# First half of the FFN input transposed by VectorE blocks and SBUF-to-SBUF DMAs instead of TensorE, with the overlapped FFN schedule moved to match

A Trainium2 kernel in Tile, reviewed for correctness before it was run.

## The reference

~~~python
import numpy as np
import jax
import jax.numpy as jnp
def _softmax(x, axis=-1):
    return jax.nn.softmax(x, axis=axis)
def _gelu(x):
    return jax.nn.gelu(x, approximate=True)
def _silu(x):
    return jax.nn.silu(x)
def _sigmoid(x):
    return jax.nn.sigmoid(x)
def _layernorm(x, axis=-1, eps=1e-05):
    m = jnp.mean(x, axis=axis, keepdims=True)
    v = jnp.var(x, axis=axis, keepdims=True)
    return (x - m) / jnp.sqrt(v + eps)
def _scatter_add(tgt, idx, src, axis=0):
    return tgt.at[idx].add(src)
def _segment_sum(src, seg, n):
    return jax.ops.segment_sum(src, seg, n)
kernel_name = 'mk_flamingo_gated_d1_seqx_r4_244abd'
def setup_inputs(seed: int=0):
    np.random.seed(seed)
    _w = jnp.asarray
    def _rec_inputs():
        import jax
        import jax.numpy as jnp
        _rk = jax.random.key(seed)
        x = -0.000125 + 0.9999 * jax.random.normal(jax.random.fold_in(_rk, 1), (4, 512, 512), jnp.float32)
        _lenS = 512 - jax.random.randint(jax.random.fold_in(_rk, 7), (4,), 0, max(1, 512 // 4) + 1, jnp.int32)
        _lenS2 = 512 - jax.random.randint(jax.random.fold_in(_rk, 8), (4,), 0, max(1, 512 // 4) + 1, jnp.int32)
        itok_BxS_13_99985 = jax.random.randint(jax.random.fold_in(_rk, 11), (4, 512), 13, 99986, jnp.int32)
        _ctx_2048P = jax.random.normal(jax.random.fold_in(_rk, 12), (4, 16, 512), jnp.float32)
        _ctx_2048c = jax.random.dirichlet(jax.random.fold_in(_rk, 512), 0.3 * jnp.ones((16,), jnp.float32), (4, 512))
        _ctx_2048t = jnp.einsum('bsk,bkd->bsd', _ctx_2048c, _ctx_2048P)
        _ctx_2048t = _ctx_2048t * jax.lax.rsqrt(jnp.mean(jnp.square(_ctx_2048t)) + 1e-12) * 0.953939
        ctx_2048 = 6.82029e-06 + 0.0200006 * (_ctx_2048t + 0.3 * jax.random.normal(jax.random.fold_in(_rk, 612), (4, 512, 512), jnp.float32))
        _g = jax.random.normal(jax.random.fold_in(_rk, 9001), (2, 1), jnp.float32)
        _g = jnp.sign(_g) * jnp.maximum(jnp.abs(_g), 1.0) + (_g == 0) * 1.0
        g_xattn = _g[0]
        g_ffn = _g[1]
        return (x, itok_BxS_13_99985, ctx_2048, g_xattn, g_ffn)
    x, itok_BxS_13_99985, ctx_2048, g_xattn, g_ffn = _rec_inputs()
    def _L0_xattn_setup():
        import jax, jax.numpy as jnp
        import numpy as np
        B, S, D = (4, 1024, 512)
        E = 4
        F = 2048 // E
        VOCAB = 25000
        key = jax.random.key(seed)
        k1, k2, k3, k4, k5 = jax.random.split(key, 5)
        hidden_states = jax.random.normal(k1, (B, S, D), dtype=jnp.float32)
        token_ids = jax.random.randint(k2, (B, S), 0, VOCAB, dtype=jnp.int64)
        Wg = jax.random.normal(k3, (E, F, D), dtype=jnp.float32) * 0.02
        Wu = jax.random.normal(k4, (E, F, D), dtype=jnp.float32) * 0.02
        Wd = jax.random.normal(k5, (E, D, F), dtype=jnp.float32) * 0.02
        return {'hidden_states': hidden_states, 'token_ids': token_ids, 'Wg': Wg, 'Wu': Wu, 'Wd': Wd}
    _L0_xattn_all = _L0_xattn_setup()
    _L0_xattn_in = {k: v for k, v in _L0_xattn_all.items() if k in ()}
    del _L0_xattn_all
    def _L0_ffn_setup():
        import jax, jax.numpy as jnp
        import numpy as np
        TOP_K = 2
        key = jax.random.key(seed)
        ks = jax.random.split(key, 5)
        B, S, D, INTER, E = (4, 512, 512, 512, 8)
        x = jax.random.normal(ks[0], (B, S, D), dtype=jnp.float32)
        w1 = jax.random.normal(ks[1], (INTER, D), dtype=jnp.float32) * (1.0 / np.sqrt(D))
        w3 = jax.random.normal(ks[2], (INTER, INTER), dtype=jnp.float32) * (1.0 / np.sqrt(INTER))
        w2 = jax.random.normal(ks[3], (D, INTER), dtype=jnp.float32) * (1.0 / np.sqrt(INTER))
        wr = jax.random.normal(ks[4], (E, D), dtype=jnp.float32) * (1.0 / np.sqrt(D))
        return {'x': x, 'w1': w1, 'w3': w3, 'w2': w2, 'wr': wr}
    _L0_ffn_all = _L0_ffn_setup()
    _L0_ffn_in = {k: v for k, v in _L0_ffn_all.items() if k in ('w1', 'w3', 'w2', 'wr')}
    del _L0_ffn_all
    return {'x': x, 'itok_BxS_13_99985': itok_BxS_13_99985, 'ctx_2048': ctx_2048, 'g_xattn': g_xattn, 'g_ffn': g_ffn, 'L0_ffn_w1': _L0_ffn_in['w1'], 'L0_ffn_w3': _L0_ffn_in['w3'], 'L0_ffn_w2': _L0_ffn_in['w2'], 'L0_ffn_wr': _L0_ffn_in['wr']}
def reference(x, itok_BxS_13_99985, ctx_2048, g_xattn, g_ffn, L0_ffn_w1, L0_ffn_w3, L0_ffn_w2, L0_ffn_wr):
    import jax
    import jax.numpy as jnp
    def _L0_xattn_ref(hidden_states, token_ids, Wg, Wu, Wd):
        import jax, jax.numpy as jnp
        import numpy as np
        B, S, D = (4, 1024, 512)
        E = 4
        F = 2048 // E
        VOCAB = 25000
        tokens_per_expert = VOCAB // E
        tid = jnp.clip(token_ids, 0, VOCAB - 1)
        expert_ids = jnp.minimum(tid // tokens_per_expert, E - 1)
        out = jnp.zeros_like(hidden_states)
        for e in range(E):
            g = jax.nn.silu(jnp.einsum('bsd,fd->bsf', hidden_states, Wg[e]))
            u = jnp.einsum('bsd,fd->bsf', hidden_states, Wu[e])
            y = jnp.einsum('bsf,df->bsd', g * u, Wd[e])
            out = jnp.where((expert_ids == e)[..., None], y, out)
        return out
    def _L0_ffn_ref(x, w1, w3, w2, wr):
        import jax, jax.numpy as jnp
        import numpy as np
        TOP_K = 2
        B, S, D = x.shape
        xr = x.reshape(-1, D)
        route_probs = jax.nn.softmax(xr @ wr.T, axis=-1)
        routes_k, indices_k = jax.lax.top_k(route_probs, TOP_K)
        gates = routes_k / jnp.sum(routes_k, axis=-1, keepdims=True)
        h = jax.nn.silu(xr @ w1.T)
        h = jax.nn.silu(h @ w3.T)
        h = h @ w2.T
        out = jnp.zeros_like(xr)
        for k in range(TOP_K):
            out = out.at[indices_k[:, k]].add(gates[:, k:k + 1] * h)
        return out.reshape(B, S, D)
    x = x + jnp.tanh(g_xattn[0]) * _L0_xattn_ref(_layernorm(x, axis=-1), itok_BxS_13_99985, ctx_2048, ctx_2048, ctx_2048)
    x = x + jnp.tanh(g_ffn[0]) * _L0_ffn_ref(_layernorm(x, axis=-1), L0_ffn_w1, L0_ffn_w3, L0_ffn_w2, L0_ffn_wr)
    return x
~~~

## The kernel before

This version passed the check below.

~~~python
from contextlib import ExitStack
import concourse.bass as bass
import concourse.tile as tile
from concourse import mybir
from concourse.masks import make_identity
from concourse._compat import with_exitstack
F32 = mybir.dt.float32
BF16 = mybir.dt.bfloat16
F16 = mybir.dt.float16
I32 = mybir.dt.int32
I16 = mybir.dt.int16
AF = mybir.ActivationFunctionType
ALU = mybir.AluOpType
AX = mybir.AxisListType
SP = mybir.EngineType.SP
ACT = mybir.EngineType.Activation
P = 128
EPS = 1e-5
BOUNDS = (6250.0, 12500.0, 18750.0)
@with_exitstack
def tile_gated_moe_ffn(
    ctx: ExitStack,
    tc: tile.TileContext,
    x: bass.AP,
    ids: bass.AP,
    ctxT: bass.AP,
    g_xattn: bass.AP,
    g_ffn: bass.AP,
    w1T: bass.AP,
    w3T: bass.AP,
    w2T: bass.AP,
    wrT: bass.AP,
    out: bass.AP,
):
    nc = tc.nc
    NT, D = x.shape
    E = ctxT.shape[0] // D
    NR = 8
    Q = wrT.shape[1]
    KC = D // P
    NJ = NT // P
    NP = NJ + 1
    NF = NJ - (E - 1)
    NC = 2 * ((NT - E * (2 * P - 1) + 2 * P - 1) // (2 * P))
    G = P // Q
    assert E == 4 and G == 4
    TB = 1024
    NB = NT // TB
    HB = TB // 2
    TT = HB // P
    assert NB == 2 and KC == 4
    const = ctx.enter_context(tc.tile_pool(name="const", bufs=1))
    MP = 6
    mp = ctx.enter_context(tc.tile_pool(name="mp", bufs=MP))
    xp = ctx.enter_context(tc.tile_pool(name="xp", bufs=6))
    work = ctx.enter_context(tc.tile_pool(name="work", bufs=3))
    small = ctx.enter_context(tc.tile_pool(name="small", bufs=4))
    ps_mm = ctx.enter_context(tc.tile_pool(name="ps_mm", bufs=2, space=bass.MemoryType.PSUM))
    ps_x = ctx.enter_context(tc.tile_pool(name="ps_x", bufs=2, space=bass.MemoryType.PSUM))
    ps_y = ctx.enter_context(tc.tile_pool(name="ps_y", bufs=1, space=bass.MemoryType.PSUM))
    ps_tp = ctx.enter_context(tc.tile_pool(name="ps_tp", bufs=2, space=bass.MemoryType.PSUM))
    ps_acc = ctx.enter_context(tc.tile_pool(name="ps_acc", bufs=1, space=bass.MemoryType.PSUM))
    positions = ExitStack()
    pos = positions.enter_context(tc.tile_pool(name="pos", bufs=1))
    on_the_way = {
        "lane", "atlane0", "atlane1", "atlane2", "passes", "what", "place", "over", "rank_in", "incl",
        "keep", "cum", "hot", "before", "later", "stepped", "behind", "ones", "place0", "number",
        "idt", "pad", "what0", "psum", "padded", "lanes", "inpass",
    }
    def ct_(shape, dtype, name):
        if name in on_the_way:
            return pos.tile(list(shape), dtype, tag=name, name=name)
        return const.tile(list(shape), dtype, tag=name, name=name)
    idt = ct_([P, NJ], I32, "idt")
    nc.sync.dma_start(idt, ids)
    gates = ct_([P, 2], F32, "gates")
    def load_w(src, name):
        w = ct_([P, KC, src.shape[1]], F32, name)
        nc.sync.dma_start(w, src.rearrange("(k p) f -> p k f", p=P))
        return w
    cum = ct_([P, E + 1, NJ], BF16, "cum")
    nc.vector.memset(cum[:, 0, :], 1.0)
    nc.vector.memset(cum[:, E, :], 0.0)
    ones = ct_([P, P], BF16, "ones")
    nc.vector.memset(ones, 1.0)
    keep = ct_([P, E, NJ], F32, "keep")
    nc.vector.memset(keep, 1.0)
    nc.vector.memset(keep[:, :, 0:1], 0.0)
    ones_f = ct_([P, 3 * E], F32, "ones_f")
    nc.vector.memset(ones_f, 1.0)
    extra = ct_([P, 3, E], F32, "extra")
    nc.vector.memset(extra[:, 0:2, :], 0.0)
    nc.vector.memset(extra[:, 2, :], float(Q - 1))
    whole = ct_([P, 3, E], I32, "whole")
    nc.vector.memset(whole[:, 0, :], -2 * P)
    nc.vector.memset(whole[:, 1, :], -P)
    nc.vector.memset(whole[:, 2, :], -Q)
    size = ct_([P, 4, E], I32, "size")
    nc.vector.memset(size[:, 0, :], 0)
    cut = ct_([P, 3 * E + 1], F32, "cut")
    nc.vector.memset(cut, 0.0)
    bounds = ct_([P, E - 1], F32, "bounds")
    for e in range(1, E):
        nc.vector.memset(bounds[:, e - 1 : e], BOUNDS[e - 1])
    NX = 3 * E - 1
    steps = ct_([P, NX], F32, "steps")
    nc.vector.memset(steps, float(D))
    for e in (E, 2 * E):
        nc.vector.memset(steps[:, e - 1 : e], float(-(E - 1) * D))
    before = ct_([P, P], BF16, "before")
    nc.gpsimd.memset(before, -1.0)
    nc.gpsimd.affine_select(
        out=before, in_=before, pattern=[[-1, P]], compare_op=ALU.is_ge,
        fill=0.0, base=0, channel_multiplier=1,
    )
    H = 6
    lane = ct_([P, P, H], I16, "lane")
    nc.gpsimd.iota(lane, pattern=[[1, P], [0, H]], base=0, channel_multiplier=0)
    passes = ct_([P, NP, NJ], I16, "passes")
    nc.gpsimd.iota(passes, pattern=[[P, NP], [0, NJ]], base=0, channel_multiplier=0)
    number = ct_([P, NJ], F16, "number")
    nc.gpsimd.iota(
        number, pattern=[[1, NJ]], base=1, channel_multiplier=NJ,
        allow_small_or_imprecise_dtypes=True,
    )
    NU = NF + (NP - NF) * G
    place0 = ct_([P, NU], F32, "place0")
    nc.gpsimd.iota(
        place0[:, 0:NF], pattern=[[P, NF]], base=0, channel_multiplier=0,
        allow_small_or_imprecise_dtypes=True,
    )
    nc.gpsimd.iota(
        place0[:, NF:NU], pattern=[[Q, NU - NF]], base=NF * P, channel_multiplier=0,
        allow_small_or_imprecise_dtypes=True,
    )
    ident = ct_([P, P], F32, "ident")
    make_identity(nc, ident)
    rank = ct_([P, TT, NR], F32, "rank")
    for e in range(NR):
        nc.gpsimd.memset(rank[:, :, e : e + 1], float(NR - e))
    tg = ct_([P, 2], F32, "tg")
    nc.scalar.activation(tg, ones_f[:, 0:2], AF.Silu)
    nc.vector.tensor_tensor(
        cum[:, 1:E, :],
        idt.unsqueeze(1).to_broadcast([P, E - 1, NJ]),
        bounds.unsqueeze(2).to_broadcast([P, E - 1, NJ]),
        ALU.is_ge,
    )
    hot = ct_([P, E, NJ], BF16, "hot")
    nc.vector.tensor_sub(hot, cum[:, 0:E, :], cum[:, 1 : E + 1, :])
    cnt = ps_mm.tile([P, 2, E, NJ], F32, tag="mm", name="cnt")
    nc.tensor.matmul(cnt[:, 0], ones, hot, start=True, stop=True)
    nc.tensor.matmul(cnt[:, 1], before, hot, start=True, stop=True)
    idle = ps_mm.tile([P, D], F32, tag="mm", name="idle")
    def busy(n):
        for _ in range(n):
            nc.tensor.matmul(idle, ones, ones.unsqueeze(1).to_broadcast([P, D // P, P]), start=True, stop=True)
    busy(10)
    incl = ct_([P, E, NJ], F32, "incl")
    nc.vector.tensor_tensor_scan(
        incl.rearrange("p e j -> p (e j)"),
        keep.rearrange("p e j -> p (e j)"),
        cnt[:, 0].rearrange("p e j -> p (e j)"),
        0.0, ALU.mult, ALU.add,
    )
    num = ct_([P, 3, E], I32, "num")
    nc.vector.tensor_tensor(
        num, incl[:, :, NJ - 1].unsqueeze(1).to_broadcast([P, 3, E]), extra, ALU.add
    )
    nc.vector.tensor_tensor(size[:, 1:4, :], num, whole, ALU.bitwise_and)
    alone = ct_([P, 3, E], I32, "alone")
    nc.vector.tensor_sub(alone, size[:, 1:4, :], size[:, 0:3, :])
    def wide(a):
        return a.unsqueeze(2).to_broadcast([P, E, NJ])
    rank_in = ct_([P, E, NJ], F32, "rank_in")
    nc.vector.tensor_add(rank_in, incl, cnt[:, 1])
    nc.vector.tensor_tensor_scan(
        cut[:, 1 : 3 * E + 1], ones_f, alone.rearrange("p h e -> p (h e)"), 0.0, ALU.mult, ALU.add
    )
    over = ct_([P, 2, E, NJ], F32, "over")
    nc.vector.tensor_tensor(
        over,
        rank_in.unsqueeze(1).to_broadcast([P, 2, E, NJ]),
        size[:, 1:3, :].unsqueeze(3).to_broadcast([P, 2, E, NJ]),
        ALU.is_ge,
    )
    jump = ct_([P, 2, E], F32, "jump")
    nc.vector.tensor_sub(
        jump.rearrange("p h e -> p (h e)"), cut[:, E : 3 * E], cut[:, 1 : 2 * E + 1]
    )
    place = ct_([P, E, NJ], F32, "place")
    nc.vector.tensor_tensor(place, rank_in, wide(cut[:, 0:E]), ALU.add)
    nc.vector.tensor_tensor(
        over, over, jump.unsqueeze(3).to_broadcast([P, 2, E, NJ]), ALU.mult
    )
    start = ct_([P, NX], F32, "start")
    nc.vector.scalar_tensor_tensor(start, cut[:, 1 : 3 * E], 0.0, steps, ALU.is_le, ALU.mult)
    nc.vector.tensor_add(place, place, over[:, 0])
    which0 = ct_([P, 1], I32, "which0")
    with nc.allow_low_precision("whole numbers below 4096"):
        nc.vector.tensor_reduce(which0, start, AX.X, ALU.add)
    nc.vector.tensor_add(place, place, over[:, 1])
    nc.vector.tensor_mul(place, place, hot)
    padded = ct_([P, NJ], I16, "padded")
    with nc.allow_low_precision("whole numbers below 4096"):
        nc.vector.tensor_reduce(padded, place.rearrange("p e j -> p j e"), AX.X, ALU.add)
    lanes = ct_([P, NJ], I16, "lanes")
    nc.vector.tensor_single_scalar(lanes, padded, P - 1, op=ALU.bitwise_and)
    inpass = ct_([P, NJ], I16, "inpass")
    nc.vector.tensor_single_scalar(inpass, padded, -P, op=ALU.bitwise_and)
    what0 = ct_([P, NJ], F16, "what0")
    nc.vector.scalar_tensor_tensor(what0, inpass, 0.0, number, ALU.is_equal, ALU.mult)
    at_lane = []
    for i, j in enumerate(range(0, NJ, H)):
        n = min(H, NJ - j)
        at = ct_([P, P, n], F16, f"atlane{i}")
        nc.vector.tensor_tensor(
            at,
            lane[:, :, 0:n],
            lanes[:, j : j + n].unsqueeze(1).to_broadcast([P, P, n]),
            ALU.is_equal,
        )
        at_lane.extend(at[:, :, k] for k in range(n))
    tok0 = ps_x.tile([P, 1], F32, tag="x", name="tok0")
    for j in range(NJ):
        nc.tensor.matmul(
            tok0, at_lane[j], what0[:, j : j + 1], start=(j == 0), stop=(j == NJ - 1)
        )
    busy(3)
    from_row0 = ct_([P, 1], I32, "from_row0")
    nc.vector.tensor_scalar(from_row0, tok0, -1.0, 0.0, ALU.add, ALU.max)
    what = ct_([P, NP, NJ], F16, "what")
    nc.vector.tensor_tensor(
        what, passes, inpass.unsqueeze(1).to_broadcast([P, NP, NJ]), ALU.is_equal
    )
    nc.vector.tensor_tensor(
        what, what, number.unsqueeze(1).to_broadcast([P, NP, NJ]), ALU.mult
    )
    tok = ps_x.tile([P, NP], F32, tag="x", name="tok")
    for j in range(NJ):
        nc.tensor.matmul(
            tok, at_lane[j], what[:, :, j], start=(j == 0), stop=(j == NJ - 1)
        )
    which = ct_([P, NU], I32, "which")
    later = ct_([P, 3 * E, NU], F32, "later")
    stepped = ct_([P, NX, NU], F32, "stepped")
    busy(10)
    from_row = ct_([P, NP], I32, "from_row")
    nc.vector.tensor_scalar(from_row, tok, -1.0, 0.0, ALU.add, ALU.max)
    nc.vector.tensor_tensor(
        later,
        place0.unsqueeze(1).to_broadcast([P, 3 * E, NU]),
        cut[:, 1 : 3 * E + 1].unsqueeze(2).to_broadcast([P, 3 * E, NU]),
        ALU.is_ge,
    )
    nc.vector.tensor_tensor(
        stepped,
        later[:, 0:NX],
        steps.unsqueeze(2).to_broadcast([P, NX, NU]),
        ALU.mult,
    )
    with nc.allow_low_precision("whole numbers below 4096"):
        nc.vector.tensor_reduce(which, stepped.rearrange("p e n -> p n e"), AX.X, ALU.add)
    first = ct_([P, NU - NF], I32, "first")
    to_row = ct_([P, NP], I32, "to_row")
    def row_tables():
        pad = ct_([P, NP], F32, "pad")
        nc.vector.tensor_scalar(pad, tok, 1.0, float(4 * NT), ALU.is_lt, ALU.mult)
        nc.vector.scalar_tensor_tensor(to_row, tok, -1.0, pad, ALU.add, ALU.add)
        pads = ct_([P, E], F32, "pads")
        nc.vector.tensor_sub(pads, size[:, 3, :], num[:, 0, :])
        behind = ct_([P, E, NU - NF], F32, "behind")
        nc.vector.tensor_tensor(
            behind,
            later[:, 2 * E : 3 * E, NF:NU],
            pads.unsqueeze(2).to_broadcast([P, E, NU - NF]),
            ALU.mult,
        )
        psum = ct_([P, NU - NF], F32, "psum")
        nc.vector.tensor_reduce(psum, behind.rearrange("p e n -> p n e"), AX.X, ALU.add)
        nc.vector.tensor_sub(psum, place0[:, NF:NU], psum)
        nc.vector.tensor_scalar(
            first, psum, float(-(NB - 1) * TB), float(TB), ALU.add, ALU.min
        )
    hT2 = [ct_([P, KC, TB + (Q if b == NB - 1 else 0)], F32, f"hT2_{b}") for b in range(NB)]
    s1 = ct_([P, KC, TB], F32, "s1")
    acc = ps_acc.tile([P, D], F32, tag="acc", name="acc")
    accT = ps_acc.tile([P, KC, NR], F32, tag="acc", name="accT")
    aT = ct_([P, KC, Q], F32, "aT")
    nc.gpsimd.memset(aT, 0.0)
    x_first = ct_([P, P], F32, "x_first")
    nc.gpsimd.memset(x_first, 0.0)
    def moments(xt, mv, name):
        st = small.tile([P, 6], F32, tag="st", name=f"st_{name}")
        nc.vector.bn_stats(st, xt)
        nc.vector.bn_aggr(mv, st)
    def inverse_roots(var, name):
        n = var.shape[1]
        v, r, q, w, rs = (
            small.tile([P, n], F32, tag=f"{t}{n}", name=f"{t}_{name}") for t in ("v", "r", "q", "w", "rs")
        )
        def square():
            if n == 1:
                nc.vector.scalar_tensor_tensor(q, r, v, r, ALU.mult, ALU.mult)
            else:
                nc.vector.tensor_mul(q, r, r)
                nc.vector.tensor_mul(q, q, v)
        nc.vector.tensor_scalar_add(v, var, EPS)
        nc.vector.tensor_scalar(
            r.bitcast(I32), v.bitcast(I32), -0.5, float(0x5F3759DF), ALU.mult, ALU.add
        )
        square()
        nc.vector.tensor_scalar(w, q, 0.375, -1.25, ALU.mult, ALU.add)
        nc.vector.tensor_mul(w, w, q)
        nc.vector.scalar_tensor_tensor(r, w, 1.875, r, ALU.add, ALU.mult)
        square()
        nc.vector.tensor_scalar(q, q, -0.5, 1.5, ALU.mult, ALU.add)
        nc.vector.tensor_mul(rs, r, q)
        return rs
    def transposed(h, name):
        tp = ps_tp.tile([P, KC * P], F32, tag="tp", name=f"tp_{name}")
        for k in range(KC):
            nc.tensor.transpose(tp[:, k * P : (k + 1) * P], h[:, k * P : (k + 1) * P], ident)
        return tp
    order = [0, 1, 2, 3, NF, 4, 5, 6, 7, NF + 1, 8, 9, NF + 2, 10, 11, NF + 3, 12]
    assert sorted(order) == list(range(NP))
    xs, x1s, mvs, rss, hs, hTs, gTs, gs, hs2, mats = {}, {}, {}, {}, {}, {}, {}, {}, {}, {}
    pairs = {}
    late = order[0:3]
    def gather(p):
        xt = xp.tile([P, D], F32, tag="x", name=f"x_{p}")
        nc.gpsimd.indirect_dma_start(
            out=xt,
            out_offset=None,
            in_=x,
            in_offset=bass.IndirectOffsetOnAxis(
                ap=from_row0
                if p == order[0]
                else (from_row if p in order[1:3] else rows_on)[:, p : p + 1],
                axis=0,
            ),
        )
        xs[p] = xt
    def pair_of(p):
        return small.tile([P, 2, 2], F32, tag="mvs", name=f"mvs_{p}")
    def normed(p, xt, mv, rs, name):
        h = work.tile([P, D], F32, tag="h", bufs=3, name=f"h_{name}{p}")
        if rs is None:
            nc.vector.tensor_scalar(h, xt, mv[:, 0:1], None, ALU.subtract)
        else:
            nc.vector.tensor_scalar(h, xt, mv[:, 0:1], rs, ALU.subtract, ALU.mult)
        return h
    def centre(p):
        hs[p] = normed(p, xs[p], mvs.pop(p), None if p in late else rss.pop(p), "a")
    def turn_in(p):
        tp = transposed(hs.pop(p), f"a{p}")
        hTs[p] = work.tile([P, KC * P], F32, tag="hT", bufs=2, name=f"hT_{p}")
        nc.scalar.copy(hTs[p], tp)
    def first_in(p):
        n = D // 2
        raw = work.tile([P, KC * P], F32, tag="h", bufs=3, name=f"raw_{p}")
        for i in range(2):
            tp = ps_tp.tile([P, n], F32, tag="tp", name=f"tp_a{p}_{i}")
            for k in range(n // P):
                c = i * n + k * P
                nc.tensor.transpose(tp[:, k * P : (k + 1) * P], xs[p][:, c : c + P], ident)
            nc.scalar.copy(raw[:, i * n : (i + 1) * n], tp)
        total = small.tile([P, 1], F32, tag="total", name="total")
        nc.vector.tensor_reduce(total, xs[p], AX.X, ALU.add)
        spread = ps_y.tile([P, P], F32, tag="y", name="spread")
        nc.tensor.matmul(spread, total.to_broadcast([P, P]), ident, start=True, stop=True)
        hTs[p] = work.tile([P, KC * P], F32, tag="hT", bufs=2, name=f"hT_{p}")
        for i in range(2):
            half = slice(i * n, (i + 1) * n)
            nc.vector.scalar_tensor_tensor(
                hTs[p][:, half].rearrange("p (k t) -> p k t", t=P),
                spread.unsqueeze(1).to_broadcast([P, n // P, P]),
                -1.0 / D,
                raw[:, half].rearrange("p (k t) -> p k t", t=P),
                ALU.mult,
                ALU.add,
            )
    units = []
    for p in order:
        if p >= NF:
            units.extend(((p,), NF + (p - NF) * G + i) for i in range(G))
        elif p >= NC:
            units.append(((p,), p))
        elif p % 2 == 0:
            units.append(((p, p + 1), p))
    loaded = []
    def load(n):
        for ps, i in units[len(loaded) : len(loaded) + n]:
            at = nc.values_load(
                look_up(i),
                engines=[SP],
                min_val=0,
                max_val=(E - 1) * D,
                skip_runtime_bounds_check_because="an expert's number, times D",
            )
            m = mp.tile([P, KC, D], F32, tag="m", name=f"m_{i}")
            nc.sync.dma_start(m, ctxT[bass.ds(at, D), :].rearrange("(k p) f -> p k f", p=P))
            for p in ps:
                mats.setdefault(p, []).append(m)
            loaded.append(i)
    def load_free(i):
        n = len(loaded)
        while n < len(units) and (
            n < MP or max(order.index(p) for p in units[n - MP][0]) < i
        ):
            n += 1
        load(n - len(loaded))
    def expert_product(out_ps, lhs, p, inside=None):
        n = P // len(mats[p])
        for k in range(KC):
            if k == KC - 1 and inside is not None:
                inside()
            for i, m in enumerate(mats[p]):
                nc.tensor.matmul(
                    out_ps[i * n : (i + 1) * n, :],
                    lhs[:, k * P + i * n : k * P + (i + 1) * n],
                    m[:, k, :],
                    start=(k == 0),
                    stop=(k == KC - 1),
                )
    def up(p, inside=None):
        z = ps_mm.tile([P, D], F32, tag="mm", name=f"z_{p}")
        hT = hTs.pop(p)
        turned = p < NF and p not in late
        if turned:
            for c in range(KC):
                for k in range(KC):
                    nc.tensor.matmul(
                        z[:, c * P : (c + 1) * P],
                        mats[p][0][:, k, c * P : (c + 1) * P],
                        hT[:, k * P : (k + 1) * P],
                        start=(k == 0),
                        stop=(k == KC - 1),
                    )
        else:
            expert_product(z, hT, p, inside)
        g = work.tile(
            [P, D], F32, tag="gT" if turned else "g", bufs=2 if turned else 1, name=f"g_{p}"
        )
        if p in late:
            rs = rss.pop(p)
            nc.scalar.activation(g, z, AF.Silu, scale=rs)
            nc.vector.scalar_tensor_tensor(g, z, rs, g, ALU.mult, ALU.mult)
        else:
            nc.scalar.activation(g, z, AF.Silu)
            nc.vector.tensor_mul(g, z, g)
        (gTs if turned else gs)[p] = g
    def turn_mid(p):
        if p not in gs:
            return
        tp = transposed(gs.pop(p), f"g{p}")
        gT = work.tile([P, KC * P], F32, tag="gT", bufs=2, name=f"gT_{p}")
        nc.scalar.copy(gT, tp)
        gTs[p] = gT
    def down(p):
        y = ps_mm.tile([P, D], F32, tag="mm", name=f"y_{p}")
        expert_product(y, gTs.pop(p), p)
        mats.pop(p)
        xt = xs.pop(p)
        nc.vector.scalar_tensor_tensor(xt, y, tg[:, 0:1], xt, ALU.mult, ALU.add)
        nc.gpsimd.indirect_dma_start(
            out=out,
            out_offset=bass.IndirectOffsetOnAxis(ap=to_row[:, p : p + 1], axis=0),
            in_=xt,
            in_offset=None,
            bounds_check=NT - 1,
            oob_is_err=False,
        )
        x1s[p] = xt
    def norms(p_in, p_out):
        xt = x1s.pop(p_out)
        mv = mvs[p_in] if p_in is not None else pair_of(p_out)[:, 1]
        both = pairs.pop(p_in) if p_in is not None else None
        if both is None:
            moments(xt, mv, f"f{p_out}")
            rs = inverse_roots(mv[:, 1:2], f"f{p_out}")
            hs2[p_out] = normed(p_out, xt, mv, rs, "f")
            return
        moments(xt, both[:, 0], f"f{p_out}")
        rs = inverse_roots(both[:, :, 1], f"f{p_out}")
        hs2[p_out] = normed(p_out, xt, both[:, 0], rs[:, 0:1], "f")
        rss[p_in] = rs[:, 1:2]
    def look_at(p):
        pairs[p] = pair_of(p)
        mvs[p] = pairs[p][:, 1]
        moments(xs[p], mvs[p], f"a{p}")
    def turn_out(p):
        tp = transposed(hs2.pop(p), f"f{p}").rearrange("p (k t) -> p k t", k=KC)
        if p < NF:
            b, t = divmod(p, TB // P)
            nc.scalar.copy(hT2[b][:, :, t * P : (t + 1) * P], tp)
            return
        for i in range(G):
            n = (p - NF) * G + i
            place = NF * P + n * Q - (NB - 1) * TB
            at = nc.values_load(
                first[0:1, n : n + 1],
                engines=[ACT],
                min_val=min(place - E * (Q - 1), TB),
                max_val=min(place, TB),
                skip_runtime_bounds_check_because="its place less at most E (Q - 1) pads, at most TB",
            )
            nc.scalar.copy(hT2[NB - 1][:, :, bass.ds(at, Q)], tp[:, :, i * Q : (i + 1) * Q])
    def route(b, lt):
        def st(name, shape=(P, TT, NR)):
            return small.tile(list(shape), F32, tag=name, name=f"{name}_{b}")
        def wide(a):
            return a.unsqueeze(2).to_broadcast([P, TT, NR])
        def first_max(src, i):
            mx = st(f"mx{i}", (P, TT))
            nc.vector.tensor_reduce(mx, src, AX.X, ALU.max)
            oh = st(f"oh{i}")
            nc.vector.tensor_tensor(oh, src, wide(mx), ALU.is_equal)
            nc.vector.tensor_mul(oh, oh, rank)
            rk = st(f"rk{i}", (P, TT))
            nc.vector.tensor_reduce(rk, oh, AX.X, ALU.max)
            nc.vector.tensor_tensor(oh, oh, wide(rk), ALU.is_equal)
            return mx, oh
        l1 = lt[:, :, 0:NR]
        m1, oh1 = first_max(l1, 1)
        l2 = st("l2")
        nc.vector.scalar_tensor_tensor(l2, oh1, -1e30, l1, ALU.mult, ALU.add)
        m2, oh2 = first_max(l2, 2)
        d = st("d", (P, TT))
        nc.vector.tensor_sub(d, m1, m2)
        yield
        half = st("half", (P, TT))
        nc.scalar.activation(half, d, AF.Tanh, scale=0.5)
        yield
        p1 = st("p1", (P, TT))
        nc.vector.tensor_scalar(p1, half, 0.5, 0.5, ALU.mult, ALU.add)
        p2 = st("p2", (P, TT))
        nc.vector.tensor_scalar(p2, half, -0.5, 0.5, ALU.mult, ALU.add)
        g = small.tile([P, TT, Q], F32, tag="g", bufs=4, name=f"g_{b}")
        nc.gpsimd.memset(g, 0.0)
        nc.vector.tensor_tensor(oh1, oh1, wide(p1), ALU.mult)
        nc.vector.tensor_tensor(oh2, oh2, wide(p2), ALU.mult)
        nc.vector.tensor_add(g[:, :, 0:NR], oh1, oh2)
        return g
    def sums_of_w1():
        h = D // 2
        a11, a12 = w1[:, 0:2, 0:h], w1[:, 2:4, 0:h]
        a21, a22 = w1[:, 0:2, h:D], w1[:, 2:4, h:D]
        ss = [ffp.tile([P, 2, h], F32, tag=f"S{i}", name=f"S{i}") for i in (1, 2, 4)]
        ss.insert(2, a21)
        w1_sums.extend((a11, a12, a22, ss))
        nc.vector.tensor_add(ss[0], a21, a22)
        yield
        nc.vector.tensor_sub(ss[1], ss[0], a11)
        yield
        nc.vector.tensor_sub(ss[2], a11, a21)
        yield
        nc.vector.tensor_sub(ss[3], a12, ss[1])
        yield
    def sums_of_w3():
        h = D // 2
        b11, b12 = w3[:, 0:2, 0:h], w3[:, 0:2, h:D]
        b21, b22 = w3[:, 2:4, 0:h], w3[:, 2:4, h:D]
        ts = [ffp.tile([P, 2, h], F32, tag=f"V{i}", name=f"V{i}") for i in range(1, 5)]
        w3_sums.extend((b11, b21, b22, ts))
        nc.vector.tensor_sub(ts[0], b12, b11)
        yield
        nc.vector.tensor_sub(ts[1], b22, ts[0])
        yield
        nc.vector.tensor_sub(ts[2], b22, b12)
        yield
        nc.vector.tensor_sub(ts[3], b21, ts[1])
        yield
    def sums_of_hT(b):
        lgs = [logits(b, half) for half in range(2)]
        b11, b12 = hT2[b][:, 0:2, 0:HB], hT2[b][:, 0:2, HB:TB]
        b21, b22 = hT2[b][:, 2:4, 0:HB], hT2[b][:, 2:4, HB:TB]
        ts = [ffp.tile([P, 2, HB], F32, tag=f"T{i}", name=f"T{i}_{b}") for i in (1, 2, 4)]
        ts.insert(2, b12)
        nc.vector.tensor_sub(ts[0], b12, b11)
        lts[b] = [turned(b, half, lg) for half, lg in enumerate(lgs)]
        nc.vector.tensor_sub(ts[1], b22, ts[0])
        nc.vector.tensor_sub(ts[2], b22, b12)
        nc.vector.tensor_sub(ts[3], b21, ts[1])
        return b11, b21, b22, ts
    def first_layer(b):
        a11, a12, a22, (sa1, sa2, sa3, sa4) = w1_sums
        b11, b21, b22, (t1, t2, t3, t4) = hT_sums[b]
        xs_, c1s, u2s, ys, c7s = {}, {}, {}, {}, {}
        late = []
        def product(out_ps, a, bb, c, start):
            for k in range(2):
                nc.tensor.matmul(
                    out_ps,
                    a[:, k, c * P : (c + 1) * P],
                    bb[:, k, :],
                    start=start and k == 0,
                    stop=k == 1,
                    skip_group_check=True,
                )
        def kept(ps, name, c):
            t = ffp.tile([P, HB], F32, tag=name, name=f"{name}_{b}_{c}")
            nc.scalar.copy(t, ps)
            return t
        def active(m, half, ps, other=None):
            to = s1[:, m, half * HB : (half + 1) * HB]
            if other is not None:
                nc.vector.tensor_add(to, ps, other)
                late.append(to)
            else:
                nc.scalar.activation(to, ps, AF.Silu)
        def catch_up():
            for to in late:
                nc.scalar.activation(to, to, AF.Silu)
            late.clear()
        def p1(c):
            xs_[c] = ps_x.tile([P, HB], F32, tag="x", name=f"X_{b}_{c}")
            product(xs_[c], a11, b11, c, True)
            c1s[c] = kept(xs_[c], "c1", c)
        def p2(c):
            z = ps_mm.tile([P, HB], F32, tag="mm", name=f"Z_{b}_{c}")
            product(z, a12, b21, c, True)
            active(c, 0, z, c1s.pop(c))
        def p6(c):
            product(xs_[c], sa2, t2, c, False)
            u2s[c] = kept(xs_[c], "u2", c)
        def p7(c):
            ys[c] = ps_y.tile([P, HB], F32, tag="y", name=f"Y_{b}_{c}")
            product(ys[c], sa3, t3, c, True)
            c7s[c] = kept(ys[c], "c7", c)
        def p5(c):
            product(xs_[c], sa1, t1, c, False)
            active(2 + c, 1, xs_[c], c7s.pop(c))
        def p4(c):
            product(ys[c], a22, t4, c, False)
            active(2 + c, 0, ys.pop(c), u2s.pop(c))
        def p3(c):
            product(xs_[c], sa4, b22, c, False)
            active(c, 1, xs_.pop(c))
        todo = [
            (p1, 0), (p2, 0), (p1, 1), (p2, 1), (p6, 0), (p7, 0), (p5, 0),
            (p4, 0), (p3, 0), (p6, 1), (p7, 1), (p5, 1), (p4, 1), (p3, 1),
        ]
        for i, (f, c) in enumerate(todo):
            f(c)
            if i % 2 == 1:
                yield
                catch_up()
    def logits(b, half):
        lg = ps_x.tile([P, P], F32, tag="x", name=f"lg_{b}_{half}")
        for k in range(KC):
            cols = hT2[b][:, k, half * HB : (half + 1) * HB].rearrange("p (t c) -> p t c", t=TT)
            for i in range(P // Q):
                nc.tensor.matmul(
                    lg[i * Q : (i + 1) * Q, :],
                    wr[:, k, :],
                    cols[:, :, i * Q : (i + 1) * Q],
                    start=(k == 0),
                    stop=(k == KC - 1),
                )
        return lg
    def turned(b, half, lg):
        lt = small.tile([P, TT, Q], F32, tag="lt", bufs=2, name=f"lt_{b}_{half}")
        nc.vector.transpose(lt.rearrange("p t q -> p (t q)"), lg)
        return lt
    def ffn(b):
        gs_ = []
        def routes():
            for half in range(2):
                gs_.append((yield from route(2 * b + half, lts[b][half])))
        looking = routes()
        for i, _ in enumerate(first_layer(b)):
            if i == 1:
                pay()
            if i > 1:
                next(looking, None)
            yield
        yield from coupled(b, 0, gs_)
        if b < NB - 1:
            yield from coupled(b, 2, gs_)
        else:
            yield from last_tiles(b, gs_)
    def gated(b, half, t, part=None):
        c0, n = (0, D) if part is None else (part * D // 2, D // 2)
        v = ps_mm.tile([P, n], F32, tag="mm", name=f"v_{b}_{half}_{t}_{c0}")
        for k in range(KC):
            nc.tensor.matmul(
                v,
                s1[:, k, half * HB + t * P : half * HB + (t + 1) * P],
                w3[:, k, c0 : c0 + n],
                start=(k == 0),
                stop=(k == KC - 1),
            )
        s2 = work.tile([P, n], F32, tag="s2", bufs=5, name=f"s2_{b}_{half}_{t}_{c0}")
        nc.scalar.activation(s2, v, AF.Silu)
        return s2
    def add(i, g, t, s2, start, stop):
        nc.tensor.matmul(
            acc[i * Q : (i + 1) * Q, :],
            g[:, t, :],
            s2,
            start=start,
            stop=stop,
            skip_group_check=True,
        )
    def pay():
        for a in owed:
            add(*a)
        owed.clear()
    def coupled(b, c0, gs_):
        n = D // 2
        b11, b21, b22, (t1, t2, t3, t4) = w3_sums
        cs = (c0, c0 + 1)
        a11s, a12s, a22s, sums = [], [], [], []
        for c in cs:
            lo, hi = slice(c * P, (c + 1) * P), slice(HB + c * P, HB + (c + 1) * P)
            a11, a12, a21, a22 = s1[:, 0:2, lo], s1[:, 2:4, lo], s1[:, 0:2, hi], s1[:, 2:4, hi]
            sa = [
                ffp.tile([P, 2, P], F32, tag=f"A{i}", bufs=2, name=f"A{i}_{b}_{c}")
                for i in (1, 2, 4)
            ]
            nc.vector.tensor_add(sa[0], a21, a22)
            nc.vector.tensor_sub(sa[1], sa[0], a11)
            sa.insert(2, a21)
            a11s.append(a11), a12s.append(a12), a22s.append(a22), sums.append(sa)
        for sa, a11, a12 in zip(sums, a11s, a12s):
            nc.vector.tensor_sub(sa[2], a11, sa[2])
            nc.vector.tensor_sub(sa[3], a12, sa[1])
        def product(to, a, bb, start):
            for k in range(2):
                nc.tensor.matmul(
                    to,
                    a[:, k, :],
                    bb[:, k, :],
                    start=start and k == 0,
                    stop=k == 1,
                    skip_group_check=True,
                )
        def keep_(name):
            return ffp.tile([P, 2, n], F32, tag=name, name=f"{name}_{b}_{c0}_v")
        def s2_tiles(half):
            return [
                work.tile([P, D], F32, tag="s2", bufs=5, name=f"s2_{b}_{half}_{c}") for c in cs
            ]
        xs_ = []
        c1 = keep_("c1")
        for i in range(2):
            xs_.append(ps_x.tile([P, n], F32, tag="x", name=f"X_{b}_{cs[i]}_v"))
            product(xs_[i], a11s[i], b11, True)
            nc.scalar.copy(c1[:, i, :], xs_[i])
        pay()
        lows = s2_tiles(0)
        z = ps_mm.tile([P, 2, n], F32, tag="mm", name=f"Z_{b}_{c0}_v")
        for i in range(2):
            product(z[:, i, :], a12s[i], b21, i == 0)
        for i in range(2):
            nc.vector.tensor_add(lows[i][:, 0:n], z[:, i, :], c1[:, i, :])
        yield
        u2, c7 = keep_("u2"), keep_("c7")
        for i in range(2):
            product(xs_[i], sums[i][1], t2, False)
            nc.scalar.copy(u2[:, i, :], xs_[i])
        y = ps_y.tile([P, 2, n], F32, tag="y", name=f"Y_{b}_{c0}_v")
        for i in range(2):
            product(y[:, i, :], sums[i][2], t3, i == 0)
        nc.scalar.copy(c7, y)
        for i in range(2):
            nc.scalar.activation(lows[i][:, 0:n], lows[i][:, 0:n], AF.Silu)
        yield
        highs = s2_tiles(1)
        for i in range(2):
            product(xs_[i], sums[i][0], t1, False)
            nc.vector.tensor_add(highs[i][:, n:D], xs_[i], c7[:, i, :])
        for i in range(2):
            product(y[:, i, :], a22s[i], t4, False)
        for i in range(2):
            nc.vector.tensor_add(highs[i][:, 0:n], y[:, i, :], u2[:, i, :])
        yield
        for i in range(2):
            product(xs_[i], sums[i][3], b22, False)
            nc.scalar.activation(lows[i][:, n:D], xs_[i], AF.Silu)
        for i in range(2):
            nc.scalar.activation(highs[i], highs[i], AF.Silu)
        first_, last_ = b == 0 and c0 == 0, b == NB - 1
        owed.extend((i, gs_[0], cs[i], lows[i], first_, False) for i in range(2))
        owed.extend((2 + i, gs_[1], cs[i], highs[i], first_, last_) for i in range(2))
        yield
    def last_tiles(b, gs_):
        g = gs_[1]
        def add_turned(t, k, s2):
            nc.tensor.matmul(
                accT[:, k, :],
                s2,
                g[:, t, 0:NR],
                start=(t == TT - 2 and k == 0),
                stop=(t == TT - 1 and k == KC - 1),
                skip_group_check=True,
            )
        s2s = [gated(b, 0, TT - 2)]
        pay()
        yield
        s2s.append(gated(b, 0, TT - 1))
        yield
        s2s.append(gated(b, 1, TT - 2))
        yield
        for i in range(2):
            add(i, gs_[0], TT - 2 + i, s2s[i], False, True)
        a = work.tile([P, D], F32, tag="g", bufs=1, name="a")
        nc.scalar.copy(a, acc)
        half0 = gated(b, 1, TT - 1, 0)
        for k in range(KC):
            add_turned(TT - 2, k, s2s[2][:, k * P : (k + 1) * P])
        tp = transposed(a, "sum")
        nc.vector.tensor_reduce(
            aT[:, :, 0:NR],
            tp.rearrange("p (k t q) -> p k q t", k=KC, t=TT)[:, :, 0:NR, :],
            AX.X,
            ALU.add,
        )
        def finish(i, s2):
            n = KC // 2
            for k in range(n):
                add_turned(TT - 1, i * n + k, s2[:, k * P : (k + 1) * P])
            ks = slice(i * n, (i + 1) * n)
            nc.vector.tensor_add(aT[:, ks, 0:NR], aT[:, ks, 0:NR], accT[:, ks, :])
        finish(0, half0)
        half1 = gated(b, 1, TT - 1, 1)
        out_product(0, KC // 2)
        finish(1, half1)
    o = []
    def out_product(i0, i1):
        if not o:
            o.append(ps_mm.tile([P, P], F32, tag="mm", name="o"))
        for i in range(i0, i1):
            for k in range(KC):
                nc.tensor.matmul(
                    o[0][k * Q : (k + 1) * Q, :],
                    aT[:, i, :],
                    w2[:, i, k * P : (k + 1) * P],
                    start=(i == 0),
                    stop=(i == KC - 1),
                )
    SHORT = 1
    last = {b: max(i for i, p in enumerate(order) if min(p // (TB // P), NB - 1) == b) for b in range(NB)}
    running, hT_sums, lts, w1_sums, w3_sums = [], {}, {}, [], []
    def step():
        if running:
            r = next(running[0], 0)
            if r == 0:
                running.pop(0)
            if r in (0, SHORT):
                step()
    held = ct_([P, NU], I32, "held")
    def look_up(i):
        return which0[0:1, :] if i == order[0] else held[0:1, i : i + 1]
    rows_on = ct_([P, NP], I32, "rows_on")
    load(1)
    for p in order[0:3]:
        gather(p)
    first_in(order[0])
    both = {p: pair_of(p) for p in order[0:4:2]}
    for i, p in enumerate(order[0:4]):
        mvs[p] = both[order[i - i % 2]][:, i % 2]
    moments(xs[order[0]], mvs[order[0]], "a0")
    nc.vector.tensor_copy(rows_on, from_row)
    nc.vector.tensor_copy(held[0:1, 1:NU], which[0:1, 1:NU])
    for p in order[3:6]:
        gather(p)
    def scales(p0, p1):
        rs = inverse_roots(both[p0][:, :, 1], f"a{p0}")
        rss[p0], rss[p1] = rs[:, 0:1], rs[:, 1:2]
    moments(xs[order[1]], mvs[order[1]], "a1")
    centre(order[1])
    scales(order[0], order[1])
    moments(xs[order[2]], mvs[order[2]], "a2")
    centre(order[2])
    load(1)
    nc.sync.dma_start(gates[:, 0:1], g_xattn.to_broadcast([P, 1]))
    nc.sync.dma_start(gates[:, 1:2], g_ffn.to_broadcast([P, 1]))
    up(order[0], inside=lambda: turn_in(order[1]))
    row_tables()
    positions.close()
    ffp = ctx.enter_context(tc.tile_pool(name="ffp", bufs=1))
    load_free(1)
    up(order[1], inside=lambda: turn_mid(order[0]))
    turn_in(order[2])
    moments(xs[order[3]], mvs[order[3]], "a3")
    scales(order[2], order[3])
    centre(order[3])
    look_at(order[4])
    nc.scalar.activation(tg, gates, AF.Tanh)
    down(order[0])
    turn_mid(order[1])
    norms(order[4], order[0])
    summing = sums_of_w1()
    summing3 = sums_of_w3()
    owed = []
    for i in range(2, NP + 2):
        if i < NP:
            up(order[i])
        if i + 1 < NP:
            turn_in(order[i + 1])
        if i + 2 < NP:
            centre(order[i + 2])
        if i + 3 < NP:
            look_at(order[i + 3])
        if i + 4 < NP:
            gather(order[i + 4])
        if i <= NP:
            down(order[i - 1])
        load_free(i)
        turn_out(order[i - 2])
        if i <= NP:
            norms(order[i + 3] if i + 3 < NP else None, order[i - 1])
        step()
        if i > NP:
            step()
        if 6 <= i < 10:
            next(summing)
        if 10 <= i < 14:
            next(summing3)
        if i == 4:
            w1 = load_w(w1T, "w1")
            wr = load_w(wrT, "wr")
        if i == 8:
            w3 = load_w(w3T, "w3")
        if i == 12:
            w2 = load_w(w2T, "w2")
        if i < NP:
            turn_mid(order[i])
        for b in range(NB):
            if last[b] == i - 2:
                hT_sums[b] = sums_of_hT(b)
                running.append(ffn(b))
        if last[0] != i - 2:
            step()
    fetched = False
    while running:
        step()
        if not fetched and len(running) == 1:
            for k in range(KC):
                nc.sync.dma_start(x_first[k * Q : k * Q + NR, :], out[0:NR, k * P : (k + 1) * P])
            fetched = True
    out_product(KC // 2, KC)
    ob = work.tile([P, P], F32, tag="ob", bufs=1, name="ob")
    nc.vector.scalar_tensor_tensor(ob, o[0], tg[:, 1:2], x_first, ALU.mult, ALU.add)
    for k in range(KC):
        eng = nc.sync if k % 2 == 0 else nc.scalar
        eng.dma_start(out[0:NR, k * P : (k + 1) * P], ob[k * Q : k * Q + NR, :])
def kernel(
    x, itok_BxS_13_99985, ctx_2048, g_xattn, g_ffn, L0_ffn_w1, L0_ffn_w3, L0_ffn_w2, L0_ffn_wr
):
    import numpy as np
    import concourse.bacc as bacc
    from concourse.bass_utils import run_bass_kernel_spmd
    x = np.asarray(x)
    B, S, D = x.shape
    c = np.asarray(ctx_2048)
    given = {
        "x": x.reshape(B * S, D),
        "ids": np.asarray(itok_BxS_13_99985).reshape(P, -1),
        "ctxT": c.transpose(0, 2, 1).reshape(-1, D),
        "g_xattn": np.asarray(g_xattn).reshape(1, 1),
        "g_ffn": np.asarray(g_ffn).reshape(1, 1),
        "w1T": np.asarray(L0_ffn_w1).T,
        "w3T": np.asarray(L0_ffn_w3).T,
        "w2T": np.asarray(L0_ffn_w2).T,
        "wrT": np.pad(np.asarray(L0_ffn_wr).T, ((0, 0), (0, 32 - len(L0_ffn_wr)))),
    }
    nc = bacc.Bacc("TRN2", target_bir_lowering=False, num_devices=1)
    arrays, args = {}, []
    for name, a in given.items():
        a = np.ascontiguousarray(a)
        arrays[f"in_{name}_dram"] = a
        args.append(
            nc.dram_tensor(
                f"in_{name}_dram", a.shape, mybir.dt.from_np(a.dtype), kind="ExternalInput"
            ).ap()
        )
    args.append(nc.dram_tensor("out_0_dram", (B * S, D), F32, kind="ExternalOutput").ap())
    with tile.TileContext(nc) as tc, tc.manual_schedule():
        tile_gated_moe_ffn(tc, *args)
    r = run_bass_kernel_spmd(nc, [arrays], core_ids=[0])
    return np.asarray(r.results[0]["out_0_dram"]).reshape(B, S, D)
~~~

## The change

The change takes the transposes of passes 0 to 7 off TensorE and the PSUM evacuation off ScalarE. ScalarE normalises each finished pass with one `AF.Identity` activation. VectorE then transposes its 32×32 blocks into the still idle `s1`, and sixteen DMAs per set of four passes carry the blocks to their partitions in `hT_sets`. Tokens come out permuted inside each half, which the FFN's sum over tokens allows. Weight loads, weight sums and the start of `ffn(0)` move to later trips to fit.

~~~diff
--- before.py
+++ after.py
@@ -281,9 +281,17 @@
         nc.vector.tensor_sub(psum, place0[:, NF:NU], psum)
         nc.vector.tensor_scalar(
             first, psum, float(-(NB - 1) * TB), float(TB), ALU.add, ALU.min
         )
-    hT2 = [ct_([P, KC, TB + (Q if b == NB - 1 else 0)], F32, f"hT2_{b}") for b in range(NB)]
+    NS = TB // P
+    SETS = NS // G
+    hT_sets = [ct_([P, G, KC, P], F32, f"hT_set{b}") for b in range(SETS)]
+    hT_last = ct_([P, KC, TB + Q], F32, "hT_last")
+    def inputs(b, half):
+        if b == 0:
+            return hT_sets[half].rearrange("p g k c -> p k g c")
+        return hT_last[:, :, half * HB : (half + 1) * HB].rearrange("p k (g c) -> p k g c", g=TT)
+    assert NB == 2 and SETS == 2
     s1 = ct_([P, KC, TB], F32, "s1")
     acc = ps_acc.tile([P, D], F32, tag="acc", name="acc")
     accT = ps_acc.tile([P, KC, NR], F32, tag="acc", name="accT")
     aT = ct_([P, KC, Q], F32, "aT")
@@ -324,9 +332,9 @@
         return tp
     order = [0, 1, 2, 3, NF, 4, 5, 6, 7, NF + 1, 8, 9, NF + 2, 10, 11, NF + 3, 12]
     assert sorted(order) == list(range(NP))
     xs, x1s, mvs, rss, hs, hTs, gTs, gs, hs2, mats = {}, {}, {}, {}, {}, {}, {}, {}, {}, {}
-    pairs = {}
+    pairs, scaled = {}, {}
     late = order[0:3]
     def gather(p):
         xt = xp.tile([P, D], F32, tag="x", name=f"x_{p}")
         nc.gpsimd.indirect_dma_start(
@@ -480,21 +488,51 @@
             moments(xt, mv, f"f{p_out}")
             rs = inverse_roots(mv[:, 1:2], f"f{p_out}")
             hs2[p_out] = normed(p_out, xt, mv, rs, "f")
             return
+        if p_out < NS:
+            x1s[p_out] = xt
         moments(xt, both[:, 0], f"f{p_out}")
         rs = inverse_roots(both[:, :, 1], f"f{p_out}")
-        hs2[p_out] = normed(p_out, xt, both[:, 0], rs[:, 0:1], "f")
         rss[p_in] = rs[:, 1:2]
+        if p_out < NS:
+            shift = small.tile([P, 1], F32, tag="shift", name=f"shift_{p_out}")
+            nc.vector.scalar_tensor_tensor(
+                shift, both[:, 0, 0:1], -1.0, rs[:, 0:1], ALU.mult, ALU.mult
+            )
+            scaled[p_out] = rs[:, 0:1], shift
+        else:
+            hs2[p_out] = normed(p_out, xt, both[:, 0], rs[:, 0:1], "f")
+    def norm_out(p):
+        rs, shift = scaled.pop(p)
+        h = work.tile([P, D], F32, tag="h", bufs=3, name=f"h_f{p}")
+        nc.scalar.activation(h, x1s.pop(p), AF.Identity, bias=shift, scale=rs)
+        hs2[p] = h
+    def turned_set(b):
+        part = s1.rearrange("p k t -> p (k t)")[:, b * KC * HB : (b + 1) * KC * HB]
+        return part.rearrange("p (q c) -> p q c", q=4)
+    def turn_set(p):
+        b, i = divmod(p, 4)
+        nc.vector.transpose(
+            turned_set(b).rearrange("p q (k i t) -> p k q i t", i=4, t=Q)[:, :, :, i, :],
+            hs2.pop(p).rearrange("p (k q t) -> p k q t", k=KC, q=4),
+        )
+    def exchange(b, gs_, eng):
+        for g in gs_:
+            for q in range(4):
+                eng.dma_start(
+                    hT_sets[b][q * Q : (q + 1) * Q, g].rearrange("p k c -> p (k c)"),
+                    turned_set(b)[g * Q : (g + 1) * Q, q, :],
+                )
     def look_at(p):
         pairs[p] = pair_of(p)
         mvs[p] = pairs[p][:, 1]
         moments(xs[p], mvs[p], f"a{p}")
     def turn_out(p):
         tp = transposed(hs2.pop(p), f"f{p}").rearrange("p (k t) -> p k t", k=KC)
         if p < NF:
-            b, t = divmod(p, TB // P)
-            nc.scalar.copy(hT2[b][:, :, t * P : (t + 1) * P], tp)
+            t = p - NS
+            nc.scalar.copy(hT_last[:, :, t * P : (t + 1) * P], tp)
             return
         for i in range(G):
             n = (p - NF) * G + i
             place = NF * P + n * Q - (NB - 1) * TB
@@ -504,9 +542,9 @@
                 min_val=min(place - E * (Q - 1), TB),
                 max_val=min(place, TB),
                 skip_runtime_bounds_check_because="its place less at most E (Q - 1) pads, at most TB",
             )
-            nc.scalar.copy(hT2[NB - 1][:, :, bass.ds(at, Q)], tp[:, :, i * Q : (i + 1) * Q])
+            nc.scalar.copy(hT_last[:, :, bass.ds(at, Q)], tp[:, :, i * Q : (i + 1) * Q])
     def route(b, lt):
         def st(name, shape=(P, TT, NR)):
             return small.tile(list(shape), F32, tag=name, name=f"{name}_{b}")
         def wide(a):
@@ -572,11 +610,11 @@
         nc.vector.tensor_sub(ts[3], b21, ts[1])
         yield
     def sums_of_hT(b):
         lgs = [logits(b, half) for half in range(2)]
-        b11, b12 = hT2[b][:, 0:2, 0:HB], hT2[b][:, 0:2, HB:TB]
-        b21, b22 = hT2[b][:, 2:4, 0:HB], hT2[b][:, 2:4, HB:TB]
-        ts = [ffp.tile([P, 2, HB], F32, tag=f"T{i}", name=f"T{i}_{b}") for i in (1, 2, 4)]
+        left, right = inputs(b, 0), inputs(b, 1)
+        b11, b12, b21, b22 = left[:, 0:2], right[:, 0:2], left[:, 2:4], right[:, 2:4]
+        ts = [ffp.tile([P, 2, TT, P], F32, tag=f"T{i}", name=f"T{i}_{b}") for i in (1, 2, 4)]
         ts.insert(2, b12)
         nc.vector.tensor_sub(ts[0], b12, b11)
         lts[b] = [turned(b, half, lg) for half, lg in enumerate(lgs)]
         nc.vector.tensor_sub(ts[1], b22, ts[0])
@@ -592,9 +630,9 @@
             for k in range(2):
                 nc.tensor.matmul(
                     out_ps,
                     a[:, k, c * P : (c + 1) * P],
-                    bb[:, k, :],
+                    bb[:, k],
                     start=start and k == 0,
                     stop=k == 1,
                     skip_group_check=True,
                 )
@@ -648,9 +686,9 @@
                 catch_up()
     def logits(b, half):
         lg = ps_x.tile([P, P], F32, tag="x", name=f"lg_{b}_{half}")
         for k in range(KC):
-            cols = hT2[b][:, k, half * HB : (half + 1) * HB].rearrange("p (t c) -> p t c", t=TT)
+            cols = inputs(b, half)[:, k]
             for i in range(P // Q):
                 nc.tensor.matmul(
                     lg[i * Q : (i + 1) * Q, :],
                     wr[:, k, :],
@@ -895,46 +933,64 @@
     summing = sums_of_w1()
     summing3 = sums_of_w3()
     owed = []
     for i in range(2, NP + 2):
+        behind_ = order[i - 2]
         if i < NP:
             up(order[i])
         if i + 1 < NP:
             turn_in(order[i + 1])
+        if behind_ < NS:
+            norm_out(behind_)
         if i + 2 < NP:
             centre(order[i + 2])
         if i + 3 < NP:
             look_at(order[i + 3])
         if i + 4 < NP:
             gather(order[i + 4])
+        if behind_ == NS - 1:
+            turn_set(behind_)
         if i <= NP:
             down(order[i - 1])
         load_free(i)
-        turn_out(order[i - 2])
+        if behind_ == NS - 1:
+            exchange(1, range(3), nc.sync)
+            exchange(1, range(3, 4), nc.gpsimd)
+        if i == 8:
+            w1 = load_w(w1T, "w1")
+            wr = load_w(wrT, "wr")
+        if i in (6, 7, 8):
+            exchange(0, ((0, 1), (2,), (3,))[i - 6], nc.sync)
+        if i == 12:
+            w3 = load_w(w3T, "w3")
+        if i == 15:
+            w2 = load_w(w2T, "w2")
+        if behind_ >= NS:
+            turn_out(behind_)
+        if i == 12:
+            turn_mid(order[i])
+            hT_sums[0] = sums_of_hT(0)
+            running.append(ffn(0))
+        step()
         if i <= NP:
             norms(order[i + 3] if i + 3 < NP else None, order[i - 1])
-        step()
         if i > NP:
             step()
-        if 6 <= i < 10:
+            step()
+        for _ in range({10: 1, 11: 2, 12: 1}.get(i, 0)):
             next(summing)
-        if 10 <= i < 14:
+        if i in (14, 15):
             next(summing3)
-        if i == 4:
-            w1 = load_w(w1T, "w1")
-            wr = load_w(wrT, "wr")
-        if i == 8:
-            w3 = load_w(w3T, "w3")
-        if i == 12:
-            w2 = load_w(w2T, "w2")
-        if i < NP:
+            next(summing3)
+        if i < NP and i != 12:
             turn_mid(order[i])
-        for b in range(NB):
-            if last[b] == i - 2:
-                hT_sums[b] = sums_of_hT(b)
-                running.append(ffn(b))
-        if last[0] != i - 2:
+        if i == NP + 1:
+            hT_sums[1] = sums_of_hT(1)
+            running.append(ffn(1))
+        else:
             step()
+        if behind_ in hs2:
+            turn_set(behind_)
     fetched = False
     while running:
         step()
         if not fetched and len(running) == 1:
~~~

## The check

The check is the build for the chip, then a run in the instruction-level simulator with its race detector on. The run must end, and the outputs must be finite and agree with the reference within bounds. The ways it can end:

A. it passes
B. a data race: two accesses to the same memory (SBUF, PSUM or DRAM) that nothing orders, a PSUM bank conflict among them
C. a semaphore race: a wait that different increments can meet, or an increment or clear that is not ordered with a wait and can change what the wait sees
D. deadlock or hang: instructions wait on each other for ever, whether the build finds the cycle, the simulator stops, or the run times out
E. NaN or inf turns up in an output or on the way
F. wrong values: finite, but they differ from the reference by more than the check allows
G. a read of memory that was never written or still holds another tile's data, or an access out of bounds
H. the build refuses the kernel: no space, an operand or instruction that the hardware rules do not allow, or a check of the builder such as low-precision accumulation
I. the chip stops the program with an error

## The review, before the run

**Layout (the riskiest part).** With `b, i = divmod(p, 4)`, `turn_set` leaves h[32g+s, 128k+32q+t] at partition 32g+t, column (q, k, i, s). `exchange` copies partitions 32g.. of block q to partitions 32q.. of slot g. So `hT_sets[b][32q+t, g, k, 32i+s]` holds feature 128k+32q+t, the layout `w1` and `wr` expect.
- Tokens are permuted within a half. `logits` and `first_layer` both read through `inputs`, so gates and activations share the order, and only sums over tokens leave the block.
- Passes below 8 lie below `NC` = 10, so they hold no pads.

**Coverage.** Each set is written by 4 transposes covering all (k, q, i, t), then by 16 DMAs covering all (g, q). Set 0 is turned at the ends of trips 2 to 5 and exchanged at 6, 7 and 8. Set 1 is turned at 7, 8, 9 and mid-trip 10, then exchanged at 10. The first read is `sums_of_hT(0)` at 12. No unwritten bytes are read.

**`s1` as scratch.** VectorE writes it, DMA reads it, and `first_layer(0)` overwrites it from trip 12. All of it is one tile, so Tile orders the write after the DMA reads.

**Slots.**
- `xp` has 6. `norm_out(order[i-2])` precedes `gather(order[i+4])`, leaving five live tiles plus the new one.
- `h` has 3. The worst trip is 5, with h_f3, the centred order[7] and h_f13. `turn_in` has already released the previous centred tile.
- `rs2` and `shift` have 4 each and live one trip.

**Step count.** `ffn(0)` yields 7+4+4 = 15 times. Trips 12 to 17 give 12 steps, and trip 18 gives three before `sums_of_hT(1)`. All of `ffn(0)` that uses `T*`, `lt` and `ps_x` is therefore emitted before they are taken again. The exhausted generator is popped in the final loop, which recurses into `ffn(1)`.

**Weight sums.**
- `w1` and `wr` load at trip 8. The four `summing` calls fall at 10, 11, 11 and 12.
- The first step at 12 uses only `a11` and `a12`. `sa4` is written at 12 and first needed by `p3` later.
- `w3` loads at 12. Its four sums are done at 14 and 15, before the eighth step (end of trip 15) enters `coupled`.

**Shapes.** `bb[:, k]` is [P, 4, 128] against a [P, 512] output, the form `busy` already uses. `b12`, `b22` and the in-place `ts[2]` need three free dims on `tensor_sub`. The Trainium skill's page on DVE scalar operands and state gives `s3s3d3_tt` three 3-D patterns; partitions are counted separately, so they fit.

**In-place `ts[2]`.** It overwrites half of `hT_sets[1]` after the logits matmuls, and Tile tracks both.

**PSUM.** The `x` tiles of `coupled(0, 2)` have their last reads before its fourth yield, so the trip-18 logits can take the slots. The early `turn_mid` at 12 takes `gT` after `down(order[11])`.

**Deadlock.** DMAs on SP and GpSimd wait only on earlier program order, and every slot reuse follows its release in that order.

**SBUF space.** `hT_sets` plus `hT_last` equal the old `hT2` pair. Only `shift` is new, 4 × 32 B. Adding up the pools with `ffp` open gives about 212,736 B per partition. The Trainium skill's SBUF page leaves about 208 KiB (212,992 B) usable, so it fits, but narrowly.

**Numerics.** x·rs − mean·rs differs from (x − mean)·rs only by fp32 rounding. A flipped top-2 choice would need a near tie.

**Least trusted place.** `nc.vector.transpose` now takes a [P, 4, 4, 32] operand with a strided output, where the only earlier use was flat. Each inner run is exactly one 32-wide block and both sides enumerate (k, q, t) alike, so any flat or batched reading gives the same result. Only a builder rule demanding 2-D would break it. SBUF headroom comes next.

A 0.76, B 0.04, C 0.01, D 0.03, E 0.01, F 0.05, G 0.02, H 0.07, I 0.01

Forecast: A.

## The result

The version passed the check.

## An earlier try

An earlier version of this change deadlocked:

~~~text
DeadlockException: Deadlock detected!
Tile lg_1_0_2148 (needed by I-2149, InstMatmult from kernel.py::692) is waiting for a slot of tag 'x' of pool 'ps_x' (bufs=2); all of that tag's slots are held by X_0_2_v_2091, X_0_3_v_2095.
If the tiles on a line above must be live at the same time, raise bufs= for their tag or give some of them another tag.
  line 1036, in kernel: with tile.TileContext(nc) as tc, tc.manual_schedule():
~~~

From that version to this one:

~~~diff
--- before.py
+++ after.py
@@ -975,6 +975,7 @@
             norms(order[i + 3] if i + 3 < NP else None, order[i - 1])
         if i > NP:
             step()
+            step()
         for _ in range({10: 1, 11: 2, 12: 1}.get(i, 0)):
             next(summing)
         if i in (14, 15):
~~~

## Why

**The `ps_x` slots at trip 18 decide this case.** Tag `x` has two buffers. `coupled(0, 2)` takes both, with `X_0_2_v` and `X_0_3_v`, and their last accesses come just before its fourth yield: `product(xs_[i], sums[i][3], b22, False)` and the `activation` after it. `ffn(0)` has 7 + 4 + 4 = 15 yields.

It starts in trip 12, which gives two steps. Trips 13 to 17 give two each, so twelve are done before trip 18. Trip 18 now gives three before `hT_sums[1] = sums_of_hT(1)`: the plain `step()` and two under `if i > NP:`. That is fifteen, so both X tiles have had their last access in the code before `logits(1, 0)` asks for a slot.

The earlier try had one step fewer, so fourteen. In code order the X tiles were written first, `lg_1_0` came next, and the X tiles' last products came after that. `lg_1_0` needed a slot held by X tiles, and the products that would let them go stood behind it, also on TensorE. The message names exactly these: `lg_1_0_2148` waiting, `X_0_2_v_2091, X_0_3_v_2095` holding. One added `step()` removed the deadlock and the version passed.

The kernel before had slack. It started `ffn(0)` at the end of trip 10, so trips 11 to 17 gave fourteen steps and trip 18 two more before the same call. Fifteen were needed, so the slack was one step. Starting in trip 12 loses the two steps of trip 11, one more than the slack, and the third step in trip 18 makes that up.

**Layout.** `turn_set` leaves feature 128k+32q+t of row 32g+s at partition 32g+t. `exchange` copies `turned_set(b)[g * Q : (g + 1) * Q, q, :]` to partitions `q * Q : (q + 1) * Q` of slot `g`. The features therefore land on the partitions that `w1` and `wr` expect. Tokens are permuted only inside a half, and `logits` and `first_layer` both read through `inputs`. The reference adds every token into a few expert rows, so token order does not matter. Leaving `g` and `q` unswapped in one of the two slices would put features against the wrong weight rows and give wrong values (not run).

**Coverage of `s1`.** Set 0 is turned at the ends of trips 2 to 5 and exchanged from trip 6. Pass 7 is turned in mid-trip 10 by `if behind_ == NS - 1:`, ahead of `exchange(1, range(3), nc.sync)`. If it were left at the end of the trip, the DMAs would read columns not yet written (not run). `first_layer(0)` overwrites `s1` only from trip 12, and Tile orders those writes after the DMA reads.

**The `x` slots of pool `xp`.** In a trip with `behind_ < NS`, passes `order[i-2]` to `order[i+3]` hold all six at its start, and `norm_out(behind_)` reads the oldest before `gather(order[i + 4])` in the code. In the other trips the oldest has its last read in the trip before.

**Weight sums.** The four `summing` calls end in trip 12, and `p3`, the first user of `sa4`, runs in the fifth step, in trip 14. The four `summing3` calls come in trips 14 and 15, before the eighth step enters `coupled`.

The two runs pin the step count. The pass covers the other places only as a whole: no run leaves any of them out. Neither the margin in SBUF nor any gain in time is shown.

## On a chip

No chip run is shown. The code now depends on a four-dimensional, strided `nc.vector.transpose` behaving on silicon as in the simulator, and on 32 small DMAs not delaying other transfers: 28 are issued from SP, like the expert loads, and four from GpSimd, like the gathers and scatters. The Trainium skill's DMA page puts a roughly fixed cost of about 2 µs on each DMA, so the speed remains to be measured.

## The review in hindsight

The forecast was right, and the step that decided it was the generator count: "Trips 12 to 17 give 12 steps, and trip 18 gives three before `sums_of_hT(1)`." With fifteen yields, that closed the `ps_x` slots exactly, and the earlier try shows that fourteen deadlock. The review also tied the count to the right buffers: "The `x` tiles of `coupled(0, 2)` have their last reads before its fourth yield."

One flaw is real. The count has no slack at all, yet the review listed the place among the safe ones and gave the transpose operand and SBUF headroom as the least trusted. Comparing it with the kernel before, which reached sixteen steps before the same call, would have shown that the later start of `ffn(0)` spent the margin.

The paragraph headed "Deadlock" is also thin. "DMAs on SP and GpSimd wait only on earlier program order" is asserted, and the compute engines, where the earlier try failed, are covered there by one general clause.

## What to carry to other kernels

When a generator interleaves one phase into another phase's loop, count its yields and the `step()` calls made before the next phase first writes a tile of a shared tag. Moving the start later removes the steps that lay between the two places (here the two of trip 11), and one missing step can leave a holder's last access behind the waiter on the same engine. For each tag with all its buffers held at the hand-over, find the holder's last access in code order and check that it comes before the next tile's first write.
